# A change to a kernel

A Trainium2 kernel in Tile for eight cores. Each change is traced through the code before it is run; then its result is given, and at the end why.

## The inputs

From the reference program:

~~~python
kernel_name = 'mk_conv_attn_hybrid_d2_conv_nchw256_r2_8e67aa'
~~~

The reference program's inputs, by name, type and shape, before any split over the cores:

~~~text
x: bfloat16 [2, 128, 32, 32]
L0_conv_gn_weight: bfloat16 [128]
L0_conv_gn_bias: bfloat16 [128]
L0_conv_qkv_weight: bfloat16 [384, 128]
L0_conv_out_weight: bfloat16 [128, 128]
L0_conv_out_bias: bfloat16 [128]
L1_attn_Wk: bfloat16 [128, 128]
L1_attn_bk: bfloat16 [128]
L1_attn_Wq: bfloat16 [128, 128]
L1_attn_bq: bfloat16 [128]
L1_attn_Wv: bfloat16 [128, 128]
L1_attn_bv: bfloat16 [128]
L1_attn_Wr: bfloat16 [128, 128]
L1_attn_br: bfloat16 [128]
L1_ffn_Wr: bfloat16 [128, 8]
L1_ffn_br: bfloat16 [8]
L1_ffn_ln_g: bfloat16 [8, 128]
L1_ffn_ln_b: bfloat16 [8, 128]
L1_ffn_W1: bfloat16 [8, 128, 512]
L1_ffn_b1: bfloat16 [8, 512]
L1_ffn_W2: bfloat16 [8, 512, 128]
L1_ffn_b2: bfloat16 [8, 128]
~~~

## The kernel

This version passes the check below.

~~~python
import math
import ml_dtypes
import numpy as np
import concourse.bass as bass
from concourse import mybir
AF = mybir.ActivationFunctionType
ALU = mybir.AluOpType
AX = mybir.AxisListType
BF = mybir.dt.bfloat16
F32 = mybir.dt.float32
I32 = mybir.dt.int32
RG = [list(range(8))]
EPS = 1e-5
SAFE = 1e30
HALF_BITS = int(np.float32(0.5).view(np.int32))
def input_shard_spec():
    return {}
def kernel(tc, ins, outs):
    nc = tc.nc
    out = outs[0]
    PE, ACT, DVE, POOL, SP = (mybir.EngineType.PE, mybir.EngineType.Activation, mybir.EngineType.DVE,
                              mybir.EngineType.Pool, mybir.EngineType.SP)
    eye = np.eye(128, dtype=np.float32)
    hmask = np.kron(np.eye(8), np.ones((16, 16))).astype(np.float32)
    one0 = np.zeros((128, 128), np.float32)
    one0[0, :] = 1.0
    cb = np.concatenate([eye, np.ones((128, 128), np.float32), one0, hmask], axis=1)
    cbf_d = nc.inline_tensor(cb.astype(ml_dtypes.bfloat16), name="cbf")
    gmask = np.kron(np.eye(16), np.full((8, 8), 1.0 / 8192)).astype(np.float32)
    hm4 = np.kron(np.eye(4), np.ones((32, 1))).astype(np.float32)
    cfm = np.concatenate([gmask, hm4, hm4 / math.sqrt(128.0), np.full((128, 2), -0.5, np.float32), np.full((128, 1), EPS, np.float32),
                          np.full((128, 5), 1.0, np.float32)], axis=1)
    cf_d = nc.inline_tensor(cfm, name="cf32")
    with (
        tc.sbuf_pool(name="const", bufs=1) as cp,
        tc.sbuf_pool(name="work", bufs=2) as wp,
        tc.psum_pool(name="psT", bufs=4) as psT,
        tc.psum_pool(name="psM", bufs=4) as psM,
        tc.manual_schedule(engines={PE, ACT, DVE, POOL}),
    ):
        def mm_tile(shape, dt=F32):
            return psM.tile(shape, dt, name="mm", tag="mm")
        def bank(shape):
            return psT.tile(shape, F32, name="t", tag="t")
        def nosync(a, b):
            tc.add_manual_dep(a.ins, b.ins.name,
                              mybir.DependencyInfo(mybir.DependencyClass.NoSync, mybir.DependencyReason.DATA),
                              reason="engine order")
        x_sb = [cp.tile([128, 1024], BF, name=f"x{b}") for b in range(2)]
        xv = ins["x"][:].rearrange("b c h w -> b c (h w)")
        cbf = cp.tile([128, 512], BF, name="cbf_sb")
        qkvw = cp.tile([32, 4, 3, 128], BF, name="qkvw")
        rows = cp.tile([32, 128], BF, name="rows")
        rows2 = cp.tile([32, 128], BF, name="rows2")
        row0 = cp.tile([128, 2, 128], BF, name="row0")
        cf = cp.tile([128, 144], F32, name="cf_sb")
        wsm = cp.tile([128, 5, 128], BF, name="wsm")
        w1_sb = cp.tile([128, 8, 512], BF, name="w1_sb")
        w2_sb = cp.tile([128, 8, 512], BF, name="w2_sb")
        xo = cp.tile([128, 2, 128], BF, name="xo")
        b1_sb = cp.tile([128, 512], BF, name="b1_sb")
        wr_sb = cp.tile([128, 8], BF, name="wr_sb")
        fbr = cp.tile([128, 8], BF, name="fbr")
        b2_sb = cp.tile([8, 128], BF, name="b2_sb")
        ez = [cp.tile([128, 4, 2, 48], BF, name=f"ez{b}") for b in range(2)]
        va = [cp.tile([128, 8, 17], BF, name=f"va{b}") for b in range(2)]
        identf = cp.tile([128, 128], F32, name="identf")
        wrf = cp.tile([128, 8], F32, name="wrf")
        V = [cp.tile([128, 8, 4, 33], BF, name=f"v{b}") for b in range(2)]
        ident, onesb, one0b = cbf[:, 0:128], cbf[:, 128:256], cbf[:, 256:384]
        hmask3 = cbf[:, 384:512].rearrange("p (h v) -> p h v", h=8)
        gmaskf, mhalf, epst = cf[:, 0:128], cf[:, 136:138], cf[:, 138:139]
        onesf = cf[:, 139:140]
        nc.sync.dma_start(out=x_sb[0][:], in_=xv[0])
        nc.scalar.dma_start(out=cbf[:, 0:128], in_=cbf_d[:, 0:128])
        nc.scalar.dma_start(out=qkvw[:], in_=ins["L0_conv_qkv_weight"][:].rearrange("(n t d) c -> d n t c", n=4, t=3))
        nc.scalar.preload_act_table_set("natural_log_exp_and_others")
        zz = cp.tile([128, 640], BF, name="zz")
        nc.vector.memset(zz[:], 0.0)
        def spin(n):
            w = bank([128, 512])
            for _ in range(n):
                nc.tensor.matmul(w[:], lhsT=zz[:, 0:128], rhs=zz[:, 128:640], start=True, stop=True)
        nc.vector.memset(rows[:], 0.0)
        nc.vector.memset(rows2[:], 0.0)
        nc.vector.memset(row0[:], 0.0)
        nc.vector.memset(b1_sb[:], 0.0)
        nc.sync.dma_start(out=cf[:], in_=cf_d[:])
        for i, n in enumerate(["L0_conv_gn_weight", "L0_conv_gn_bias"]):
            nc.sync.dma_start(out=rows[i : i + 1, :], in_=ins[n][:].unsqueeze(0))
        nc.sync.dma_start(out=x_sb[1][:], in_=xv[1])
        nc.sync.dma_start(out=cbf[:, 128:512], in_=cbf_d[:, 128:512])
        for i, n in enumerate(["L0_conv_out_weight", "L1_attn_Wk", "L1_attn_Wq", "L1_attn_Wv", "L1_attn_Wr"]):
            nc.sync.dma_start(out=wsm[:, i, :], in_=ins[n][:])
        nc.sync.dma_start(out=rows2[8:16, :], in_=ins["L1_ffn_ln_g"][:])
        nc.sync.dma_start(out=rows2[16:24, :], in_=ins["L1_ffn_ln_b"][:])
        nc.sync.dma_start(out=wr_sb[:], in_=ins["L1_ffn_Wr"][:])
        nc.sync.dma_start(out=fbr[:], in_=ins["L1_ffn_br"][:].unsqueeze(0).broadcast_to([128, 8]))
        nc.sync.dma_start(out=b2_sb[:], in_=ins["L1_ffn_b2"][:])
        nc.sync.dma_start(out=b1_sb[0:8, :], in_=ins["L1_ffn_b1"][:])
        for hf in range(2):
            nc.sync.dma_start(out=w1_sb[:, 4 * hf : 4 * hf + 4, :],
                              in_=ins["L1_ffn_W1"][4 * hf : 4 * hf + 4].rearrange("e d h -> d e h"))
        for hf in range(2):
            nc.sync.dma_start(out=w2_sb[:, 4 * hf : 4 * hf + 4, :].rearrange("p e (hc d) -> p e hc d", hc=4),
                              in_=ins["L1_ffn_W2"][4 * hf : 4 * hf + 4].rearrange("e (p hc) d -> p e hc d", hc=4))
        pid = nc.gpsimd.partition_id()
        for i, n in enumerate(["L1_attn_br", "L1_attn_bv"]):
            nc.gpsimd.dma_start(out=rows2[i : i + 1, :], in_=ins[n][:].unsqueeze(0))
        nc.gpsimd.dma_start(out=row0[0:1, 0, :], in_=ins["L0_conv_out_bias"][:].unsqueeze(0))
        nc.gpsimd.dma_start(out=row0[0:1, 1, :], in_=ins["L1_attn_bq"][:].unsqueeze(0))
        def own(b):
            nc.gpsimd.tensor_copy(
                out=xo[:, b, :].unsqueeze(2),
                in_=x_sb[b][:].rearrange("p (d j) -> p d j", j=8)[:, :, bass.ds(pid, 1)])
        own(0)
        def pool_fill():
            own(1)
            for b in range(2):
                nc.gpsimd.memset(V[b][:, :, :, 32:33], 1.0)
            nc.gpsimd.tensor_copy(out=identf[:], in_=ident)
        def pool_fill2():
            for b in range(2):
                nc.gpsimd.memset(ez[b][:], 0.0)
                nc.gpsimd.memset(va[b][:, :, 16:17], 1.0)
        def pool_late():
            nc.gpsimd.tensor_copy(out=wrf[:], in_=wr_sb[:])
        G = cp.tile([128, 4, 128], BF, name="G")
        wvT = cp.tile([128, 128], BF, name="wvT")
        cols = cp.tile([128, 32], F32, name="cols")
        gbb = cp.tile([128, 1], BF, name="gbb")
        beta = cp.tile([128, 5], F32, name="beta")
        INV = 1.0 / math.sqrt(128.0)
        def s_w1():
            pt = mm_tile([128, 32], BF)
            nc.tensor.transpose(pt[:], rows[:], ident[0:32, 0:32])
            nc.vector.tensor_copy(out=cols[:], in_=pt[:])
            yield
            pgm = mm_tile([128, 4, 128])
            for h in range(4):
                nc.tensor.matmul(pgm[:, h, :], lhsT=qkvw[:, h, 0, :], rhs=qkvw[:, h, 1, :], start=True, stop=True)
            pt = mm_tile([128, 4, 32], BF)
            for h in range(4):
                nc.tensor.transpose(pt[:, h, :], qkvw[:, h, 2, :], ident[0:32, 0:32])
            nc.scalar.activation(out=G[:], in_=pgm[:], func=AF.Copy, scale=INV)
            pv = pt
            nc.vector.tensor_copy(out=gbb[:], in_=cols[:, 1:2])
            nc.vector.tensor_copy(out=wvT[:], in_=pv[:].rearrange("c h d -> c (h d)"))
            yield
            pt = mm_tile([128, 5])
            nc.tensor.matmul(pt[:, 0:1], lhsT=wvT[:], rhs=gbb[:], start=True, stop=True)
            for h in range(4):
                nc.tensor.matmul(pt[:, 1 + h : 2 + h], lhsT=G[:, h, :], rhs=gbb[:], start=True, stop=True)
            yield
            nc.vector.tensor_copy(out=beta[:], in_=pt[:])
            yield
        QK, XN, ON, T1, PKQ, ALLP, QT, R2, PAY = ([None, None] for _ in range(9))
        bad = cp.tile([128, 2], F32, name="bad")
        zr = [cp.tile([128, 4], F32, name=f"zr{b}") for b in range(2)]
        PT = [cp.tile([128, 8, 4, 128], BF, name=f"pT{b}") for b in range(2)]
        JUNK = cp.tile([128, 2, 1024], BF, name="junk")
        def s_gn(b):
            mv = wp.tile([128, 2], F32, name="gmv")
            gs = wp.tile([128, 6], F32, name="gs")
            nc.scalar.activation(out=JUNK[:, 0, :], in_=x_sb[b][:], func=AF.Square, accum_out=mv[:, 1:2])
            if b == 1:
                yield
            nc.vector.tensor_scalar(out=JUNK[:, 1, :], in0=x_sb[b][:], scalar1=1.0, scalar2=0.0, op0=ALU.mult, op1=ALU.add,
                                    accum_out=mv[:, 0:1])
            yield
            pg = mm_tile([128, 2])
            nc.tensor.matmul(pg[:], lhsT=gmaskf, rhs=mv[:], start=True, stop=True)
            yield
            nc.vector.tensor_copy(out=gs[:, 0:2], in_=pg[:])
            nc.vector.scalar_tensor_tensor(out=gs[:, 2:3], in0=gs[:, 0:1], scalar=gs[:, 0:1], in1=gs[:, 1:2],
                                           op0=ALU.mult, op1=ALU.subtract)
            xno = wp.tile([128, 128], BF, name="xno")
            xn = wp.tile([128, 1024], BF, name="xn")
            qk = wp.tile([128, 4, 128], BF, name="qk")
            QK[b], XN[b] = qk, xn
            half = [(xn[:, 512 * i : 512 * i + 512], x_sb[b][:, 512 * i : 512 * i + 512]) for i in range(2)]
            if b == 0:
                nc.scalar.activation(out=gs[:, 3:4], in_=gs[:, 2:3], func=AF.Ln, scale=-1.0, bias=epst)
                nc.scalar.activation(out=gs[:, 3:4], in_=gs[:, 3:4], func=AF.Exp, scale=-0.5)
            else:
                nc.gpsimd.tensor_scalar(out=gs[:, 3:4], in0=gs[:, 2:3], scalar1=-1.0, scalar2=EPS, op0=ALU.mult, op1=ALU.add)
                nc.gpsimd.tensor_tensor(out=gs[:, 3:4], in0=gs[:, 3:4], in1=mhalf[:, 0:1], op=ALU.pow)
            yield
            nc.vector.tensor_scalar(out=gs[:, 3:4], in0=gs[:, 3:4], scalar1=cols[:, 0:1], scalar2=None, op0=ALU.mult)
            nc.vector.tensor_scalar(out=xno[:], in0=xo[:, b, :], scalar1=gs[:, 0:1], scalar2=gs[:, 3:4], op0=ALU.subtract, op1=ALU.mult)
            nc.vector.tensor_scalar(out=half[0][0], in0=half[0][1], scalar1=gs[:, 0:1], scalar2=gs[:, 3:4],
                                    op0=ALU.subtract, op1=ALU.mult)
            yield
            ps = [mm_tile([128, 1, 128]), mm_tile([128, 3, 128])]
            for h in range(4):
                nc.tensor.matmul(ps[min(h, 1)][:, max(h - 1, 0), :], lhsT=G[:, h, :], rhs=xno[:], start=True, stop=True)
            for i in range(2):
                if b == 0 and i == 0:
                    nc.scalar.activation(out=qk[:, 0, :], in_=ps[0][:, 0, :], func=AF.Identity, bias=beta[:, 1:2])
                elif i == 0:
                    nc.vector.tensor_scalar(out=qk[:, 0, :], in0=ps[0][:, 0, :], scalar1=beta[:, 1:2], scalar2=None, op0=ALU.add)
                else:
                    nc.vector.tensor_tensor(out=qk[:, 1:4, :], in0=ps[1][:],
                                            in1=beta[:, 2:5].unsqueeze(2).broadcast_to([128, 3, 128]), op=ALU.add)
            yield
            nc.vector.tensor_scalar(out=half[1][0], in0=half[1][1], scalar1=gs[:, 0:1], scalar2=gs[:, 3:4],
                                    op0=ALU.subtract, op1=ALU.mult)
            yield
        def s_v(b):
            xn, v = XN[b], V[b]
            for i in range(2):
                pv = mm_tile([128, 4, 128])
                for t in range(4):
                    kt = 4 * i + t
                    nc.tensor.matmul(pv[:, t, :], lhsT=xn[:, 128 * kt : 128 * kt + 128], rhs=wvT[:],
                                     start=True, stop=True)
                yield
                nc.vector.tensor_copy(out=v[:, 4 * i : 4 * i + 4, :, 0:32], in_=pv[:].rearrange("p t (h d) -> p t h d", h=4))
                yield
        def s_t(b):
            xn, qk = XN[b], QK[b]
            for kt in range(8):
                t = bank([128, 4, 128])
                nc.tensor.matmul(t[:], lhsT=xn[:, 128 * kt : 128 * kt + 128], rhs=qk[:], start=True, stop=True)
                nc.scalar.activation(out=PT[b][:, kt, :, :], in_=t[:], func=AF.Exp)
                yield
        def pv_mm(po, pt_sb, v, kts):
            for kt in kts:
                for h in range(4):
                    nc.tensor.matmul(po[:, h, :], lhsT=pt_sb[:, kt, h, :], rhs=v[:, kt, h, :],
                                     start=(kt == 0 and h == 0), stop=(kt == 7 and h == 3))
        def normalise(po, on, check=None):
            rc = wp.tile([128, 4], F32, name="rc")
            nc.vector.reciprocal(rc[:].unsqueeze(2), po[:, :, 32:33])
            nc.vector.tensor_tensor(out=on[:], in0=po[:, :, 0:32], in1=rc[:].unsqueeze(2).broadcast_to([128, 4, 32]), op=ALU.mult)
            if check is not None:
                nc.vector.tensor_tensor(out=check[:].unsqueeze(2), in0=po[:, :, 32:33], in1=rc[:].unsqueeze(2), op=ALU.max)
        def s_pv(b):
            po = mm_tile([128, 4, 33])
            for i in range(2):
                pv_mm(po, PT[b], V[b], range(4 * i, 4 * i + 4))
                yield
            on = wp.tile([128, 4, 32], BF, name="on")
            normalise(po, on, zr[b])
            PAY[b] = wp.tile([128, 18], F32, name="pay")
            nc.vector.tensor_reduce(out=PAY[b][:, 17:18], in_=zr[b][:], axis=AX.X, op=ALU.max)
            ON[b] = on
            yield
        def attn_safe(b, on, sx):
            xn, v, qk = XN[b], V[b], QK[b]
            mpad = wp.tile([128, 4, 32], F32, name="mpad", bufs=1)
            nc.vector.memset(mpad[:], 0.0)
            mh = wp.tile([128, 4, 2], F32, name="mh", bufs=1)
            for h in range(4):
                for i in range(2):
                    nc.tensor.matmul(sx[:], lhsT=qk[:, h, :], rhs=xn[:, 512 * i : 512 * i + 512],
                                     start=True, stop=True)
                    nc.vector.tensor_reduce(out=mh[:, h, i : i + 1], in_=sx[:], axis=AX.X, op=ALU.max, negate=True)
            nc.vector.tensor_tensor(out=mpad[:, :, 0:1], in0=mh[:, :, 0:1], in1=mh[:, :, 1:2], op=ALU.min)
            nc.tensor.transpose(sx[:, 0:128], mpad[:].rearrange("p h i -> p (h i)"), identf[:])
            mT = wp.tile([128, 128], BF, name="mT", bufs=1)
            nc.vector.tensor_copy(out=mT[:], in_=sx[:, 0:128])
            pt_sb = wp.tile([128, 8, 4, 128], BF, name="pT2", bufs=1)
            t = sx[:].rearrange("p (j q) -> p j q", j=4)
            for h in range(4):
                for i in range(2):
                    nc.tensor.matmul(t, lhsT=onesb[32 * h : 32 * h + 1, :],
                                     rhs=mT[32 * h : 32 * h + 1, :].unsqueeze(1).broadcast_to([1, 4, 128]),
                                     start=True, stop=False)
                    for j in range(4):
                        kt = 4 * i + j
                        nc.tensor.matmul(t[:, j, :], lhsT=xn[:, 128 * kt : 128 * kt + 128], rhs=qk[:, h, :], start=False, stop=(j == 3))
                    nc.scalar.activation(out=pt_sb[:, 4 * i : 4 * i + 4, h, :], in_=t, func=AF.Exp)
            po = sx[:, 0:132].rearrange("p (h d) -> p h d", h=4)
            pv_mm(po, pt_sb, v, range(8))
            normalise(po, on)
        wsmT = cp.tile([128, 5, 128], BF, name="wsmT")
        cols2 = cp.tile([128, 32], F32, name="cols2")
        bvb = cp.tile([128, 1], BF, name="bvb")
        dconst = cp.tile([128, 1], F32, name="dconst")
        gd = cp.tile([128, 8], F32, name="gd")
        M = cp.tile([128, 8, 128], BF, name="M")
        wt = cp.tile([128, 8, 512], BF, name="wt")
        woT, wkT, wrT = wsmT[:, 0, :], wsmT[:, 1, :], wsmT[:, 4, :]
        wqvT = wsmT[:, 2:4, :]
        def s_w2():
            pt = mm_tile([128, 5, 128], BF)
            for t in range(5):
                nc.tensor.transpose(pt[:, t, :], wsm[:, t, :], ident)
            yield
            nc.vector.tensor_copy(out=wsmT[:], in_=pt[:])
            yield
            pt = mm_tile([128, 32], BF)
            nc.tensor.transpose(pt[:], rows2[:], ident[0:32, 0:32])
            nc.vector.tensor_copy(out=cols2[:], in_=pt[:])
            nc.vector.tensor_copy(out=bvb[:], in_=cols2[:, 1:2])
            nc.gpsimd.tensor_tensor(out=gd[:], in0=cols2[:, 16:24], in1=cols2[:, 8:16], op=ALU.subtract)
            nc.gpsimd.tensor_scalar(out=gd[:], in0=gd[:], scalar1=1.0 / 128, scalar2=1.0, op0=ALU.mult, op1=ALU.mult)
            yield
            pt = mm_tile([128, 1])
            nc.tensor.matmul(pt[:], lhsT=wrT, rhs=bvb[:], start=True, stop=True)
            nc.vector.tensor_add(out=dconst[:], in0=pt[:], in1=cols2[:, 0:1])
            yield
        def s_m():
            nc.gpsimd.tensor_scalar(out=b1_sb[0:8, :], in0=b1_sb[0:8, :], scalar1=1.0 / 128, scalar2=1.0, op0=ALU.mult, op1=ALU.mult)
            for e in range(8):
                nc.gpsimd.tensor_scalar(out=M[:, e, :], in0=ident, scalar1=cols2[:, 8 + e : 9 + e], scalar2=gd[:, e : e + 1],
                                        op0=ALU.mult, op1=ALU.add)
                yield
        def s_wf():
            for e in range(8):
                pw = bank([128, 512])
                nc.tensor.matmul(pw[:], lhsT=ident[:, e : e + 1].broadcast_to([128, 128]), rhs=b1_sb[:], start=True, stop=False)
                nc.tensor.matmul(pw[:], lhsT=M[:, e, :], rhs=w1_sb[:, e, :], start=False, stop=True)
                nc.scalar.activation(out=wt[:, e, :], in_=pw[:], func=AF.Copy)
                yield
        def s_chain(b, safe=False):
            pot = mm_tile([128, 128], BF)
            nc.tensor.transpose(pot[:], ON[b][:].rearrange("p h d -> p (h d)"), ident)
            p1 = mm_tile([128, 128])
            nc.tensor.matmul(p1[:], lhsT=xo[:, b, :], rhs=ident, start=True, stop=False)
            nc.tensor.matmul(p1[:], lhsT=one0b, rhs=row0[:, 0, :], start=False, stop=False)
            oT = wp.tile([128, 128], BF, name="oT")
            nc.vector.tensor_scalar(out=oT[:], in0=pot[:], scalar1=beta[:, 0:1], scalar2=None, op0=ALU.add)
            yield
            nc.tensor.matmul(p1[:], lhsT=oT[:], rhs=woT, start=False, stop=True)
            st = wp.tile([128, 6], F32, name="st1")
            nc.vector.bn_stats(st[:], p1[:])
            mv = wp.tile([128, 2], F32, name="mv1")
            nc.vector.bn_aggr(mv[:], st[:])
            rs = wp.tile([128, 1], F32, name="rs1")
            t1 = wp.tile([128, 128], F32, name="t1")
            T1[b] = t1
            if b == 1:
                nc.scalar.activation(out=rs[:], in_=mv[:, 1:2], func=AF.Ln, bias=epst)
                nc.scalar.activation(out=rs[:], in_=rs[:], func=AF.Exp, scale=-0.5)
            else:
                nc.vector.tensor_scalar(out=rs[:], in0=mv[:, 1:2], scalar1=EPS, scalar2=None, op0=ALU.add)
                nc.gpsimd.tensor_tensor(out=rs[:], in0=rs[:], in1=mhalf[:, 0:1], op=ALU.pow)
            yield
            tn = wp.tile([128, 128], BF, name="tn")
            nc.vector.tensor_scalar(out=tn[:], in0=p1[:], scalar1=mv[:, 0:1], scalar2=rs[:, 0:1], op0=ALU.subtract, op1=ALU.mult)
            pay = wp.tile([128, 18], F32, name="pay") if safe else PAY[b]
            yield
            pk = mm_tile([128, 128])
            nc.tensor.matmul(pk[:], lhsT=tn[:], rhs=wkT, start=True, stop=not safe)
            pqv = mm_tile([128, 2, 128])
            nc.tensor.matmul(pqv[:], lhsT=tn[:], rhs=wqvT, start=True, stop=False)
            nc.tensor.matmul(pqv[:, 0, :], lhsT=one0b, rhs=row0[:, 1, :], start=False, stop=True)
            PKQ[b] = pqv
            if safe:
                pkT = mm_tile([128, 128])
                nc.tensor.matmul(pkT[:], lhsT=wkT, rhs=tn[:], start=True, stop=True)
                nm = wp.tile([128, 1], BF, name="nm")
                nc.vector.tensor_reduce(out=nm[:], in_=pkT[:], axis=AX.X, op=ALU.max, negate=True)
                dg = wp.tile([128, 128], BF, name="dg")
                nc.vector.tensor_scalar(out=dg[:], in0=ident, scalar1=nm[:, 0:1], scalar2=None, op0=ALU.mult)
                nc.tensor.matmul(pk[:], lhsT=onesb, rhs=dg[:], start=False, stop=True)
                nc.vector.tensor_copy(out=pay[:, 17:18], in_=nm[:])
            nc.scalar.activation(out=ez[b][:, :, :, 0:16], in_=pk[:].rearrange("p (q s i) -> p q s i", q=4, s=2), func=AF.Exp)
            nc.scalar.activation(out=va[b][:, :, 0:16], in_=pqv[:, 1, :].rearrange("p (h v) -> p h v", h=8), func=AF.Copy)
            yield
            ezf = ez[b][:].rearrange("p q s i -> p (q s i)")
            pc = mm_tile([128, 17])
            for s in range(2):
                for qd in range(4):
                    nc.tensor.matmul(pc[32 * qd : 32 * qd + 32, :], lhsT=ezf[:, 96 * qd + 32 * s : 96 * qd + 32 * s + 32],
                                     rhs=va[b][:, 2 * qd + s, :], start=(s == 0), stop=(s == 1))
            nc.vector.tensor_copy(out=pay[:, 0:17], in_=pc[:])
            ALLP[b] = xchg(pay)
            yield
            nc.vector.tensor_scalar(out=t1[:], in0=p1[:], scalar1=dconst[:, 0:1], scalar2=None, op0=ALU.add)
            yield
        def xchg(pay):
            allp = wp.tile([128, 8, 18], F32, name="allp")
            with tc.collective(replica_groups=RG, shared_outs=[allp[:]], sems=1) as cc:
                (recv,) = cc.sems
                cc.remote_dma_broadcast_einops(allp[:], pay[:], remote_sem=recv, repeat="R p f -> S p R f")
                cc.wait_inc(recv, 16, acquire=[allp[:]])
            return allp
        def s_q(b):
            qm = wp.tile([128, 8], F32, name="qm")
            q3 = PKQ[b][:, 0, :].rearrange("p (h c) -> p h c", h=8)
            nc.vector.tensor_reduce(out=qm[:].unsqueeze(2), in_=q3, axis=AX.X, op=ALU.max)
            qe = wp.tile([128, 8, 16], F32, name="qe")
            nc.vector.tensor_tensor(out=qe[:], in0=q3, in1=qm[:].unsqueeze(2).broadcast_to([128, 8, 16]), op=ALU.subtract)
            nc.scalar.activation(out=qe[:], in_=qe[:], func=AF.Exp)
            yield
            qs = wp.tile([128, 8], F32, name="qs")
            nc.vector.tensor_reduce(out=qs[:].unsqueeze(2), in_=qe[:], axis=AX.X, op=ALU.add)
            nc.vector.reciprocal(qs[:], qs[:])
            qn = wp.tile([128, 8, 16], BF, name="qn")
            nc.vector.tensor_tensor(out=qn[:], in0=qe[:], in1=qs[:].unsqueeze(2).broadcast_to([128, 8, 16]), op=ALU.mult)
            yield
            pqt = mm_tile([128, 128], BF)
            nc.tensor.transpose(pqt[:], qn[:].rearrange("p h c -> p (h c)"), ident)
            qT = wp.tile([128, 128], BF, name="qT")
            nc.vector.tensor_copy(out=qT[:], in_=pqt[:])
            QT[b] = qT
            yield
        def s_b(b, safe=False):
            allp, t1 = ALLP[b], T1[b]
            cs = wp.tile([128, 18], F32, name="cs")
            if safe:
                nM = wp.tile([128, 1], F32, name="nM")
                nc.vector.tensor_reduce(out=nM[:], in_=allp[:, :, 17], axis=AX.X, op=ALU.min)
                w = wp.tile([128, 8], F32, name="w")
                nc.vector.tensor_scalar(out=w[:], in0=allp[:, :, 17], scalar1=-1.0, scalar2=nM[:, 0:1], op0=ALU.mult, op1=ALU.add)
                nc.scalar.activation(out=w[:], in_=w[:], func=AF.Exp)
                cw = wp.tile([128, 8, 17], F32, name="cw")
                nc.vector.tensor_tensor(out=cw[:], in0=allp[:, :, 0:17], in1=w[:].unsqueeze(2).broadcast_to([128, 8, 17]), op=ALU.mult)
                nc.vector.tensor_reduce(out=cs[:, 0:17].unsqueeze(2), in_=cw[:].rearrange("p s v -> p v s"), axis=AX.X, op=ALU.add)
            else:
                nc.vector.tensor_reduce(out=cs[:].unsqueeze(2), in_=allp[:].rearrange("p s v -> p v s"), axis=AX.X, op=ALU.add)
            yield
            rz = wp.tile([128, 1], F32, name="rz")
            nc.vector.reciprocal(rz[:], cs[:, 16:17])
            cblk = wp.tile([128, 8, 16], BF, name="cblk")
            nc.vector.scalar_tensor_tensor(out=cblk[:], in0=cs[:, 0:16].unsqueeze(1).broadcast_to([128, 8, 16]), scalar=rz[:, 0:1],
                                           in1=hmask3, op0=ALU.mult, op1=ALU.mult)
            if not safe:
                nc.gpsimd.tensor_tensor(out=bad[:, b : b + 1], in0=cs[:, 16:17], in1=rz[:], op=ALU.add)
                nc.gpsimd.tensor_tensor(out=bad[:, b : b + 1], in0=bad[:, b : b + 1], in1=cs[:, 17:18], op=ALU.add)
            yield
            pa = mm_tile([128, 128])
            nc.tensor.matmul(pa[:], lhsT=cblk[:].rearrange("p h v -> p (h v)"), rhs=QT[b][:], start=True, stop=True)
            a_sb = wp.tile([128, 128], BF, name="a_sb")
            nc.vector.tensor_copy(out=a_sb[:], in_=pa[:])
            yield
            po2 = mm_tile([128, 128])
            nc.tensor.matmul(po2[:], lhsT=wrT, rhs=a_sb[:], start=True, stop=True)
            t2 = wp.tile([128, 128], F32, name="t2")
            nc.vector.tensor_add(out=t2[:], in0=po2[:], in1=t1[:])
            yield
            st = wp.tile([128, 6], F32, name="st2")
            nc.vector.bn_stats(st[:], t2[:])
            mv = wp.tile([128, 2], F32, name="mv2")
            nc.vector.bn_aggr(mv[:], st[:])
            yield
            ve = wp.tile([128, 2], F32, name="ve2")
            nc.vector.tensor_scalar(out=ve[:, 0:1], in0=mv[:, 1:2], scalar1=1.0 + EPS, scalar2=EPS * EPS, op0=ALU.mult, op1=ALU.add)
            nc.vector.tensor_scalar(out=ve[:, 1:2], in0=mv[:, 1:2], scalar1=1.0, scalar2=EPS, op0=ALU.mult, op1=ALU.add)
            sc = wp.tile([128, 2], F32, name="sc2")
            nc.gpsimd.tensor_tensor(out=sc[:, 0:1], in0=ve[:, 0:1], in1=mhalf[:, 0:1], op=ALU.pow)
            nc.gpsimd.tensor_tensor(out=sc[:, 1:2], in0=ve[:, 1:2], in1=mhalf[:, 0:1], op=ALU.pow)
            yield
            xf = wp.tile([128, 128], BF, name="xf")
            nc.vector.tensor_scalar(out=xf[:], in0=t2[:], scalar1=mv[:, 0:1], scalar2=sc[:, 0:1], op0=ALU.subtract, op1=ALU.mult)
            pxt = mm_tile([128, 128], BF)
            nc.tensor.transpose(pxt[:], xf[:], ident)
            u = wp.tile([128, 128], F32, name="u")
            nc.vector.tensor_scalar(out=u[:], in0=t2[:], scalar1=mv[:, 0:1], scalar2=sc[:, 1:2], op0=ALU.subtract, op1=ALU.mult)
            xT = wp.tile([128, 128], BF, name="xT")
            nc.vector.tensor_scalar(out=xT[:], in0=pxt[:], scalar1=1.0, scalar2=None, op0=ALU.add)
            R2[b] = [t2, u, xT, None, None]
            yield
        def s_r(b):
            t2, u = R2[b][:2]
            put = mm_tile([128, 128])
            nc.tensor.transpose(put[:], u[:], identf[:])
            uT = wp.tile([128, 128], F32, name="uT")
            nc.vector.tensor_copy(out=uT[:], in_=put[:])
            yield
            pl = mm_tile([128, 8])
            nc.tensor.matmul(pl[:], lhsT=uT[:], rhs=wrf[:], start=True, stop=True)
            L = wp.tile([128, 8], F32, name="L")
            nc.vector.tensor_add(out=L[:], in0=pl[:], in1=fbr[:])
            top = wp.tile([128, 8], F32, name="top")
            nc.vector.max(top[:], L[:])
            nb = wp.tile([128, 1], F32, name="nb")
            nc.vector.tensor_scalar(out=nb[:], in0=top[:, 0:1], scalar1=top[:, 1:2], scalar2=-0.5, op0=ALU.add, op1=ALU.mult)
            mk = wp.tile([128, 8], F32, name="mk")
            nc.vector.tensor_scalar(out=mk[:], in0=L[:], scalar1=top[:, 1:2], scalar2=0.5, op0=ALU.is_ge, op1=ALU.mult)
            th = wp.tile([128, 8], F32, name="th")
            nc.scalar.activation(out=th[:], in_=L[:], func=AF.Tanh, bias=nb[:, 0:1])
            yield
            g = wp.tile([128, 8], F32, name="g")
            nc.vector.scalar_tensor_tensor(out=g[:], in0=th[:], scalar=1.0, in1=mk[:], op0=ALU.add, op1=ALU.mult)
            R2[b][3] = g
            pgt = mm_tile([8, 128])
            nc.tensor.transpose(pgt[:], g[:], identf[:])
            gT = wp.tile([8, 128], BF, name="gT")
            nc.vector.tensor_copy(out=gT[:], in_=pgt[:])
            yield
            pb = mm_tile([128, 128])
            nc.tensor.matmul(pb[:], lhsT=gT[:], rhs=b2_sb[:], start=True, stop=True)
            acc = wp.tile([128, 128], F32, name="acc")
            nc.vector.tensor_add(out=acc[:], in0=pb[:], in1=t2[:])
            R2[b][4] = acc
            yield
        HB = {}
        def s_up(b):
            xT = R2[b][2]
            for e in range(8):
                ph = bank([128, 4, 128])
                for hc in range(4):
                    nc.tensor.matmul(ph[:, hc, :], lhsT=wt[:, e, :].rearrange("c (p hc) -> c hc p", hc=4)[:, hc, :], rhs=xT[:],
                                     start=True, stop=True)
                hb = wp.tile([128, 4, 128], BF, name="hb", bufs=16)
                nc.scalar.activation(out=hb[:], in_=ph[:], func=AF.Gelu)
                HB[b, e] = hb
                yield
        OB = [None, None]
        def s_dn(b):
            for e in range(8):
                g, acc = R2[b][3:5]
                py = mm_tile([128, 128])
                for hc in range(4):
                    nc.tensor.matmul(py[:], lhsT=HB[b, e][:, hc, :], rhs=w2_sb[:, e, 128 * hc : 128 * hc + 128],
                                     start=(hc == 0), stop=(hc == 3))
                if e < 7:
                    nc.vector.scalar_tensor_tensor(out=acc[:], in0=py[:], scalar=g[:, e : e + 1], in1=acc[:], op0=ALU.mult, op1=ALU.add)
                else:
                    ob = wp.tile([128, 128], BF, name="ob")
                    nc.vector.scalar_tensor_tensor(out=ob[:], in0=py[:], scalar=g[:, e : e + 1], in1=acc[:], op0=ALU.mult, op1=ALU.add)
                    OB[b] = ob
                yield
        def s_out(b):
            pf = mm_tile([128, 128], BF)
            nc.tensor.transpose(pf[:], OB[b][:], ident)
            fin = wp.tile([128, 128], BF, name="fin")
            nc.vector.tensor_copy(out=fin[:], in_=pf[:])
            allx = wp.tile([128, 8, 128], BF, name="allx")
            with tc.collective(replica_groups=RG, shared_outs=[allx[:]], sems=1) as cc:
                (recv,) = cc.sems
                cc.remote_dma_broadcast_einops(allx[:], fin[:], remote_sem=recv, repeat="R p f -> S p R f")
                cc.wait_inc(recv, 16, acquire=[allx[:]])
            yield
            fo = wp.tile([128, 128, 8], BF, name="fo")
            od = out[b].rearrange("c h w -> c (h w)")
            for i in range(2):
                o, a = fo[:, 64 * i : 64 * i + 64, :].rearrange("p d j -> p j d"), allx[:, :, 64 * i : 64 * i + 64]
                if i == 0 or b == 0:
                    nc.vector.tensor_copy(out=o, in_=a)
                else:
                    nc.scalar.activation(out=o, in_=a, func=AF.Copy)
                nc.sync.dma_start(out=od[:, 512 * i : 512 * i + 512], in_=fo[:, 64 * i : 64 * i + 64, :].rearrange("p d j -> p (d j)"))
            yield
        def s_flag():
            pf = mm_tile([1, 2])
            nc.tensor.matmul(pf[:], lhsT=onesf, rhs=bad[:], start=True, stop=True)
            fs = cp.tile([1, 2], F32, name="fs")
            nc.vector.tensor_copy(out=fs[:], in_=pf[:])
            fl = cp.tile([1, 1], F32, name="fl")
            nc.vector.tensor_scalar(out=fl[:], in0=fs[:, 0:1], scalar1=fs[:, 1:2], scalar2=SAFE, op0=ALU.add, op1=ALU.is_le)
            FLAG.append(fl)
            yield
            FLAG.append(nc.values_load(FLAG[0][:].bitcast(I32)))
            yield
        FLAG = []
        def s_safe():
            with tc.If(FLAG[1] < HALF_BITS):
                for b in range(2):
                    on = wp.tile([128, 4, 32], BF, name="on")
                    sx = mm_tile([128, 512])
                    attn_safe(b, on, sx)
                    ON[b] = on
                    for stage in (s_chain(b, True), s_q(b), s_b(b, True), s_r(b)):
                        for _ in stage:
                            pass
                    up, dn = s_up(b), s_dn(b)
                    for _ in range(8):
                        next(up), next(dn)
                    for _ in s_out(b):
                        pass
            yield
        live = {}
        def go(*names):
            for n in names:
                n, _, c = n.partition("*")
                if n not in live:
                    f, a = n.rstrip("01"), n[len(n.rstrip("01")):]
                    live[n] = globals_[f](int(a)) if a else globals_[f]()
                for _ in range(int(c or 1)):
                    next(live[n], None)
        globals_ = dict(gn=s_gn, w=s_w1, v=s_v, fl=s_flag, safe=s_safe, t=s_t, pv=s_pv, ww=s_w2, wf=s_wf, m=s_m, ch=s_chain, q=s_q, b=s_b,
                        r=s_r, up=s_up, dn=s_dn, out=s_out)
        spin(8)
        go("gn0*3")
        pool_fill()
        go("w*2", "gn1")
        spin(3)
        go("w", "gn0", "w", "gn0", "v0", "t0*2", "gn1*2", "t0*2", "gn0", "gn1")
        pool_fill2()
        go("v0*2", "ww", "t0", "t0", "gn1", "t0*2", "gn1", "ww", "pv0", "v0", "t1", "gn1", "ww", "t1", "v1", "m*4", "t1")
        go("pv0", "t1", "v1", "v1", "pv0", "t1", "ch0", "t1", "ww", "ch0", "v1", "m*4", "t1", "ch0", "t1", "pv1", "wf", "pv1", "wf", "pv1", "ch0", "ch1", "ch0", "ch1")
        go("q0", "wf", "ch0", "wf")
        pool_late()
        go("ch1", "b0", "ch1", "q0", "b0")
        go("q0", "ch1", "b0", "wf", "q1", "b0", "b1", "b0", "b1", "wf", "b0")
        nc.scalar.preload_act_table_set("gelu_and_others")
        go("q1", "b0", "q1", "up0", "ch1", "b1", "up0", "b1", "wf", "r0", "b1", "up0", "b1", "wf", "r0", "up0", "r0", "b1", "up0", "r0", "up0", "dn0", "r1", "up0", "dn0", "r1", "up0")
        go("dn0", "up1", "r1", "dn0", "up1", "r1", "dn0", "up1", "dn0", "up1", "dn0", "fl", "up1", "dn0", "up1", "out0", "dn1", "up1", "dn1", "fl", "dn1", "up1", "dn1", "dn1", "out0", "dn1*3")
        go("out1", "out1", "safe")
        assert all(next(g, None) is None for g in live.values())
~~~

## The check

Each version is built for the chip and then run in the instruction-level simulator with its race detector on. The run must end, and the outputs must be finite and agree with the reference within bounds. A version can fail by a data race, a semaphore race, a deadlock, NaN or inf, wrong values, a read of memory that it has not written, or a refusal by the build. The simulator fills memory that was never written with NaN and refuses most reads of bytes that still belong to an earlier tile. Tile gives a tile its slot at its first write; tiles of one tag take their slots in the order in which the code first writes them, while other ready work may be reordered; a deadlock over slots is found when the kernel is built. The race detector takes semaphore waits and drains, with what follows from them, as order. Queue order serves between TensorE's matmuls and transposes, except in the row-tile case below; on another engine it does not order a compute instruction's write after an earlier compute instruction's read, whatever the distance. It also counts as data races, when nothing orders them, two engines on one PSUM bank and 32-partition quadrant, reads included; two matmuls from different row tiles of one tiling mode into one bank and quadrant; and two Pool instructions in which different Q7 cores both read or both write the same 16 partitions, the cores being counted from each operand's start partition. A wait on an engine's compute instruction covers its earlier compute instructions. Most reads of SBUF or PSUM bytes last written under another tensor's name are refused, padding included.

## Change 1, to the kernel above

~~~diff
--- before.py
+++ after.py
@@ -311,7 +311,9 @@
             for e in range(8):
                 pw = bank([128, 512])
                 nc.tensor.matmul(pw[:], lhsT=ident[:, e : e + 1].broadcast_to([128, 128]), rhs=b1_sb[:], start=True, stop=False)
+                yield
                 nc.tensor.matmul(pw[:], lhsT=M[:, e, :], rhs=w1_sb[:, e, :], start=False, stop=True)
+                yield
                 nc.scalar.activation(out=wt[:, e, :], in_=pw[:], func=AF.Copy)
                 yield
         def s_chain(b, safe=False):
@@ -449,7 +451,7 @@
             pxt = mm_tile([128, 128], BF)
             nc.tensor.transpose(pxt[:], xf[:], ident)
             u = wp.tile([128, 128], F32, name="u")
-            nc.vector.tensor_scalar(out=u[:], in0=t2[:], scalar1=mv[:, 0:1], scalar2=sc[:, 1:2], op0=ALU.subtract, op1=ALU.mult)
+            nc.gpsimd.tensor_scalar(out=u[:], in0=t2[:], scalar1=mv[:, 0:1], scalar2=sc[:, 1:2], op0=ALU.subtract, op1=ALU.mult)
             xT = wp.tile([128, 128], BF, name="xT")
             nc.vector.tensor_scalar(out=xT[:], in0=pxt[:], scalar1=1.0, scalar2=None, op0=ALU.add)
             R2[b] = [t2, u, xT, None, None]
@@ -583,13 +585,11 @@
         go("w", "gn0", "w", "gn0", "v0", "t0*2", "gn1*2", "t0*2", "gn0", "gn1")
         pool_fill2()
         go("v0*2", "ww", "t0", "t0", "gn1", "t0*2", "gn1", "ww", "pv0", "v0", "t1", "gn1", "ww", "t1", "v1", "m*4", "t1")
-        go("pv0", "t1", "v1", "v1", "pv0", "t1", "ch0", "t1", "ww", "ch0", "v1", "m*4", "t1", "ch0", "t1", "pv1", "wf", "pv1", "wf", "pv1", "ch0", "ch1", "ch0", "ch1")
-        go("q0", "wf", "ch0", "wf")
+        go("pv0", "t1", "v1", "v1", "pv0", "t1", "ch0", "t1", "ww", "ch0", "v1", "m*4", "t1", "ch0", "t1", "pv1", "wf*3", "pv1", "wf*3", "pv1", "ch0", "ch1", "ch0", "ch1")
+        go("q0", "wf*5")
         pool_late()
-        go("ch1", "b0", "ch1", "q0", "b0")
-        go("q0", "ch1", "b0", "wf", "q1", "b0", "b1", "b0", "b1", "wf", "b0")
+        go("ch1", "ch0", "b0", "ch1", "wf*3", "q0", "b0", "q0", "ch1", "b0", "wf*2", "b0", "q1", "wf*2")
         nc.scalar.preload_act_table_set("gelu_and_others")
-        go("q1", "b0", "q1", "up0", "ch1", "b1", "up0", "b1", "wf", "r0", "b1", "up0", "b1", "wf", "r0", "up0", "r0", "b1", "up0", "r0", "up0", "dn0", "r1", "up0", "dn0", "r1", "up0")
-        go("dn0", "up1", "r1", "dn0", "up1", "r1", "dn0", "up1", "dn0", "up1", "dn0", "fl", "up1", "dn0", "up1", "out0", "dn1", "up1", "dn1", "fl", "dn1", "up1", "dn1", "dn1", "out0", "dn1*3")
-        go("out1", "out1", "safe")
+        go("b0", "wf", "b0", "q1", "wf*2", "b1", "b0", "q1", "up0", "wf*2", "b1", "ch1", "b1", "up0", "wf", "b1", "up0", "b1", "r0", "up0", "b1", "r0", "up0", "b1", "r0")
+        go("up0", "r0", "dn0", "up0", "r1", "dn0", "up0", "r1", "up1", "dn0", "r1", "up1", "dn0", "r1", "up1", "dn0", "up1", "dn0", "up1", "dn0*2", "up1", "out0", "dn1*2", "up1", "dn1*2", "up1", "dn1*4", "out1", "fl", "out0", "fl", "out1", "safe")
         assert all(next(g, None) is None for g in live.values())
~~~

### Trace

1. The diff, hunk by hunk.
   - `s_wf`: two new `yield`s, so each `e` takes three stages (first matmul, second matmul, ACT copy). It touches psT tag "t" (4 banks) and `wt`.
   - `s_b`: `u` is written by `nc.gpsimd.tensor_scalar` instead of `nc.vector`. Operands are `t2`, `mv`, `sc`; the output is `u` [128,128] F32.
   - `go` lists: `wf` is re-counted, `ch0`, `b0`, `b1`, `q1`, `r*`, `up*` and `dn*` are reordered, and `fl` and `out0` move to the tail. They touch psM tag "mm" (4 banks), psT, and the collectives.

2. Is `s_wf` driven to its end? It now needs 24 steps. The lists give 3+3 = 6, then `wf*5` 11, `wf*3` 14, `wf*2` 16, `wf*2` 18, then `wf` 19, `wf*2` 21, `wf*2` 23, `wf` 24. That is all eight `e`. The final assert cannot catch a shortfall, because a bare yield also returns None, so the other generators have to be counted by hand.

3. The other counts.
   - ch0: five steps by the end of the second line, then one more, 6. ch1: 2, then steps 3, 4, 5 before the gelu preload and 6 after it.
   - q0: 1, then 2 and 3. q1: step 1 before the preload, 2 and 3 after.
   - b0: steps 1 to 4 before the preload, 5, 6, 7 after. b1: seven, all after.
   - r0 4, r1 4, up0 8, up1 8, dn0 8 (six singles and `*2`), dn1 2+2+4 = 8, out0 2, out1 2, fl 2, safe 1.
   
   Every generator is finished.

4. Does each Python handover exist before it is used?
   - `ALLP[0]` is set at ch0 step 5, before b0 step 1; `ALLP[1]` at ch1 step 5, before b1 step 1.
   - `QT[0]` (q0 step 3) precedes b0 step 3; `QT[1]` (q1 step 3) precedes b1 step 3.
   - `t1` is written at ch0 step 6, before b0 step 4. For b = 1, ch1 step 6 stands right before b1 step 3, so before b1 step 4.
   - `R2[0]` is set at b0 step 7, before up0 step 1 and r0 step 1; `R2[1]` at b1 step 7, before r1 and up1.
   - `g` and `acc` come from r0 steps 3 and 4, before the first `dn0`; r1 step 4 precedes `dn1`.
   - `HB[1, e]`: two `dn1` after six `up1`, four after seven, eight after eight.

5. Can `up0` read a `wt` slice before its copy is in the code? up0 step 1 (e = 0) follows `wf` step 21, so slices 0 to 6 are written. Step 24 writes slice 7 before up0 step 3, and up0 needs slice 7 only at step 8. Each slice is written in time. `M` and `b1_sb` are complete by the second `m*4`, ahead of the first `wf`.

6. Could splitting `s_wf` corrupt the accumulation? Between `start=True, stop=False` and `start=False, stop=True` other PE work now runs: for e = 6, b0 step 6 and q1 step 2 lie between; for e = 5, `b0` and `q1` tiles. The PSUM page of the Trainium skill says that a first matmul clears bits only over its own 2 KiB bank. `pw` is [128,512] F32, a whole bank, and two live tiles do not share one. The partial sum survives.

7. psT slots. First trip: e = 0 completes within `wf*3`. Middle: e = 3 has both matmuls in `wf*5` and its copy in the next `wf*3`; no other "t" tile is first written between. Last: the order is e5, e6, up0(0), e7, up0(1), up0(2). While `pw` of e7 is open, only up0(1) is first written before its copy. It takes a slot freed by e5 or earlier, whose copy was step 18. ACT order is gelu up0(0), gelu up0(1), copy e7, and none of these waits on a PE instruction placed behind a slot request that needs it. No cycle arises.

8. psM slots, where long-lived tiles matter. After ch1 step 2 the held ones are `p1` of b = 0, `pqv` of b = 0 and `p1` of b = 1: three.
   - q0 step 1 ends `pqv` 0; ch0 step 6 ends `p1` 0, and both DVE reads precede ch1 step 4 in code order.
   - ch1 step 4 takes `pk` and `pqv`: held are p1_1, pk, pqv_1. `pk` ends with the `ez` exp.
   - `pqt` for q0, `pc` at ch1 step 5, `pa` and `po2` each end with their following DVE read, with only p1_1 and pqv_1 held beside them.
   - q1 step 1 ends pqv_1. `pxt`, `pqt` and b1's `pa` run beside p1_1 at most, and ch1 step 6 ends that.
   
   Could slots go strictly in rotation, so that `p1` 1 blocks the fourth later tile? Already in the first kernel `p1` of b = 0 outlives many later "mm" tiles (`ww`, `v1`, `pk`, `pqv`, `pot`, `p1`, `pc`), and slots come from a free pool. At most four are held, with no request left that needs a later release.

9. The tail: `r`, `dn`, `out` and `fl` tiles each have one reader group right behind them. DVE order is r0 step 4, then `dn0`; `r1` is interleaved with no tile held across steps. This is clear.

10. `u` on Pool. All operands are SBUF F32: `t2`, `mv[:, 0:1]`, `sc[:, 1:2]`, `u`; PSUM is not involved, which matters since GpSimd cannot reach it. The form with two pointer scalars already appears in `s_m` on Pool. Who writes the operands? `t2` and `mv` are DVE writes, `sc` is a Pool write one stage earlier. The GPSIMD page warns that consecutive Pool instructions do not join the Q7 cores. Here every operand starts at partition 0, so each core reads only partitions it wrote, and Tile tracks the RAW on `sc` anyway. The reader is PE's `nc.tensor.transpose(put[:], u[:], identf[:])`, a tracked cross-engine dependency.

11. Does the Pool queue now block? Its order is sc of b0, u of b0, bad of b1, sc of b1, u of b1. `u` of b0 needs only b0's data. `bad` of b1 needs `ALLP[1]`, whose exchange was issued at ch1 step 5. `u` has two buffers; the reuse in `s_safe` waits on the transpose. Nothing waits backwards.

12. Table sets: ch1's Ln and Exp (step 2), the `ez` exp (step 4) and q1's Exp (step 1) all stand before the gelu preload. Afterwards come Copy, Tanh and Gelu, as listed.

13. Collectives and flag. out1 step 1 now precedes out0 step 2, so both broadcasts finish before out0 is copied. `allx` has two buffers, each collective takes its own `sems=1` and contains its own `wait_inc(recv, 16, ...)`. The order is identical on all cores. How the builder places the wait is not in the printed code. `bad` has both columns from b0 step 2 and b1 step 2, ahead of `fl`. `FLAG[1]` is appended by the second `fl`, before `safe`. The repeated DRAM writes in `s_safe` follow tracked DMAs.

14. Weighing: no fault was met. The riskiest new access is Pool's `u` between the Pool write of `sc` and the PE transpose; the same start partitions and Tile's tracked dependency close it. Next is the psM occupancy around ch1 steps 4 and 5, closed by q0 step 1 and ch0 step 6 coming earlier. The forecast is a pass, with a small remainder for slot handling and for the overlapping output collectives.

Verdict before the run: it passes the check (chance of passing: 90 in 100).

### Result

The version passed the check.

## Why change 1 passed

A near version read memory that it had not written, or went out of bounds:

~~~text
concourse.bass_interp.WorkerFailure: Worker process crashed during simulation: 1 (exit code 1), 2 (exit code 1), 4 (exit code 1), 5 (exit code 1), 6 (exit code 1), 7 (exit code 1), 8 (exit code 1)
Worker 1 raised RuntimeError: Attempt to read data for sbuf tensor t1_520 (id: 76) accessed memory that's uninitialized
(The other workers' errors are in this exception's `raised`, and on stderr.)
~~~

From that version to this one:

~~~diff
--- before.py
+++ after.py
@@ -591,5 +591,5 @@
         go("ch1", "ch0", "b0", "ch1", "wf*3", "q0", "b0", "q0", "ch1", "b0", "wf*2", "b0", "q1", "wf*2")
         nc.scalar.preload_act_table_set("gelu_and_others")
-        go("b0", "wf", "b0", "q1", "wf*2", "b1", "b0", "q1", "up0", "wf*2", "b1", "b1", "up0", "wf", "b1", "up0", "b1", "r0", "up0", "b1", "r0", "up0", "b1", "r0", "ch1")
+        go("b0", "wf", "b0", "q1", "wf*2", "b1", "b0", "q1", "up0", "wf*2", "b1", "ch1", "b1", "up0", "wf", "b1", "up0", "b1", "r0", "up0", "b1", "r0", "up0", "b1", "r0")
         go("up0", "r0", "dn0", "up0", "r1", "dn0", "up0", "r1", "up1", "dn0", "r1", "up1", "dn0", "r1", "up1", "dn0", "up1", "dn0", "up1", "dn0*2", "up1", "out0", "dn1*2", "up1", "dn1*2", "up1", "dn1*4", "out1", "fl", "out0", "fl", "out1", "safe")
         assert all(next(g, None) is None for g in live.values())
~~~

The place that could most easily have broken is the position of the sixth `ch1` step. `T1[b] = t1` already runs in the second `s_chain` step, so `s_b(1)` obtains the handle whether or not data exists. The only write is the last stage, `nc.vector.tensor_scalar(out=t1[:], in0=p1[:], scalar1=dconst[:, 0:1], ...)`. The only reader is the fourth `s_b` step, `nc.vector.tensor_add(out=t2[:], in0=po2[:], in1=t1[:])`.

Here ch1 runs twice on the `"pv0", "t1", "v1"` line and three more times before the gelu preload. The sixth call stands in `"b1", "ch1", "b1"`, after b1 step 2 and before step 3, so the write comes one b1 step before the one that reads.

In the near version `"ch1"` closes that `go` list, after all seven b1 calls. Its message names `t1_520` as uninitialized; it gives no instruction, but in that order only the b = 1 tile of that name is read before its write, by that add. The two versions differ only in that call's place. The deciding rule comes from the message and the check: a tile must be written before it is read. The order itself is in the code.

On a chip. No chip run of this version is shown, and a pass in the simulator leaves that open.

The trace in hindsight. The forecast was right, and step 4 decided it: "ch1 step 6 stands right before b1 step 3".

Step 6 is false where it says other PE work runs "for e = 6, b0 step 6 and q1 step 2": those stages hold DVE and Pool work only, so no PE instruction separates the matmuls of e = 6. For e = 5, b0 step 4 brings the `po2` matmul, while q1 step 1 has none. The conclusion about banks stands.

Step 12 is false in "Afterwards come Copy, Tanh and Gelu": the `s_safe` arm also holds Exp and Ln.

Step 8 is false in its list of later tiles that `p1` of b = 0 outlives: the last `v1` tile is first written at v1 step 3, before ch0 step 1, and `p1` of b = 1 is read at ch1 step 6, after ch0 step 6. Its other entries bear the point out.

Step 13 is false in "both broadcasts finish before out0 is copied", and it left the builder's wait open. `cc.wait_inc` holds no engine here and makes this core's later accesses of the acquired buffer wait, so the copy of out0 waits for its own `allx`, not for out1's. The pass settles, for the check, the slot doubts of steps 7 and 8.

To carry over. When generator stages are re-ordered, count each producer's calls up to the stage that writes a tile, not the one that publishes its handle, and compare that with the consumer stage that reads it.
